# A change to a kernel

A Trainium2 kernel in raw Bass. Each change is traced through the code before it is run; then its result is given, and at the end why.

## The inputs

From the reference program:

~~~python
kernel_name = 'mk_early_fusion_embed_d1_tok_img768_r4_5ec75c'
~~~

The reference program's inputs, by name, type and shape:

~~~text
x: float32 [32, 3, 96, 96]
x_txt: int32 [32, 128]
mask_BS_i1_0: int32 [32, 128]
L0_tok_gamma: float32 [3840]
L0_tok_beta: float32 [3840]
L0_tok_W: float32 [3840, 192]
L0_tok_b: float32 [192]
L0_txt_emb_word: float32 [8000, 192]
L0_txt_emb_pos: float32 [1024, 192]
L0_txt_emb_ln_s: float32 [192]
L0_txt_emb_ln_b: float32 [192]
L0_txt_Wq: float32 [4, 192, 192]
L0_txt_bq: float32 [4, 192]
L0_txt_Wk: float32 [4, 192, 192]
L0_txt_bk: float32 [4, 192]
L0_txt_Wv: float32 [4, 192, 192]
L0_txt_bv: float32 [4, 192]
L0_txt_Wo: float32 [4, 192, 192]
L0_txt_bo: float32 [4, 192]
L0_txt_ln1_s: float32 [4, 192]
L0_txt_ln1_b: float32 [4, 192]
L0_txt_W1: float32 [4, 192, 768]
L0_txt_b1: float32 [4, 768]
L0_txt_W2: float32 [4, 768, 192]
L0_txt_b2: float32 [4, 192]
L0_txt_ln2_s: float32 [4, 192]
L0_txt_ln2_b: float32 [4, 192]
L0_attn_Wi: float32 [192, 384]
L0_attn_bi: float32 [384]
L0_attn_Wconv: float32 [192, 4]
L0_attn_bconv: float32 [192]
L0_attn_Wdt: float32 [192, 192]
L0_attn_bdt: float32 [192]
L0_attn_WB: float32 [192, 3072]
L0_attn_bB: float32 [3072]
L0_attn_WC: float32 [192, 3072]
L0_attn_bC: float32 [3072]
L0_attn_A_log: float32 [192, 16]
L0_attn_D: float32 [192]
L0_attn_Wo: float32 [192, 192]
L0_attn_bo: float32 [192]
L0_ffn_slot_params: float32 [192, 8, 4]
L0_ffn_scale: float32 []
L0_ffn_W_down: float32 [8, 192, 24]
L0_ffn_b_down: float32 [8, 24]
L0_ffn_W_up: float32 [8, 24, 192]
L0_ffn_b_up: float32 [8, 192]
~~~

## The kernel

This version passes the check below. Parts that the changes do not touch are left out, as marked.

~~~python
from contextlib import ExitStack
import numpy as np
import concourse.bass as bass
from concourse import mybir
ALU = mybir.AluOpType
ACT = mybir.ActivationFunctionType
# ... lines 7 to 12 stand in the diff
D1 = D - P
B = 32
S = 128
N_IMG = 36
T = N_IMG + S
# ... lines 18 to 22 left out
WIN = 64
N_PAD = WIN
EPS_TXT = 1e-12
EPS = 1e-5
# ... lines 27 to 32 stand in the diff
HID = 24
HEADS_OF_GROUP = [(0, 1, 8), (2, 3, 10), (4, 5, 9), (6, 7, 11)]
def text_encoder(nc, io, sem, H, consts):
    ident, ident_bf, band, half = (consts[k] for k in ("ident", "ident_bf", "band", "half"))
    with ExitStack() as ctx:
        def sb(name, shape, dt=F32):
            return ctx.enter_context(nc.sbuf_tensor(name, shape, dt))
        def psum(name, shape, dt=F32):
            return ctx.enter_context(nc.psum_tensor(name, shape, dt))
# ... lines 42 to 61 left out
        bank = [psum(f"txt_bank{i}", [P, 512]) for i in range(8)]
        def norm_rows(pool, chain, n, x, mean, var_eps, scale, shift, out):
            nc.gpsimd.tensor_tensor(rstd[:], var_eps, half[:], ALU.pow).then_inc(chain, 1)
            nc.gpsimd.tensor_tensor(ln_y[:, 0, :], x, mean.to_broadcast([P, D]), ALU.subtract).then_inc(chain, 1)
            pool.wait_ge(chain, n + 2)
            nc.gpsimd.tensor_tensor(ln_y[:, 1, :], ln_y[:, 0, :], rstd[:].to_broadcast([P, D]), ALU.mult).then_inc(chain, 1)
            pool.wait_ge(chain, n + 3)
            nc.gpsimd.tensor_tensor(ln_y[:, 2, :], ln_y[:, 1, :], scale, ALU.mult).then_inc(chain, 1)
            pool.wait_ge(chain, n + 4)
            return nc.gpsimd.tensor_tensor(out, ln_y[:, 2, :], shift, ALU.add)
        s_const = sem("txt_constants_set")
        with ExitStack() as emb_ctx:
            def tmp(name, shape, dt=F32):
                return emb_ctx.enter_context(nc.sbuf_tensor(name, shape, dt))
            ids = tmp("ids", [P, B], I32)
            ids_f = tmp("ids_f", [P, 3, B])
            rows_of = tmp("rows_of", [P, B], I32)
            pos = tmp("pos", [P, D])
            mask_i = tmp("mask_i", [P, B * S], I32)
            emb_s, emb_b = tmp("emb_s", [P, D]), tmp("emb_b", [P, D])
# ... lines 82 to 89 left out
            with nc.Block() as block:
# ... lines 91 to 98 left out
                def _(dve):
                    V = io["emb"].shape[0]
# ... lines 101 to 103 left out
                    nc.vector.tensor_scalar(ids_f[:, 1, :], ids_f[:, 0, :], 0.0, float(V),
                                            ALU.is_lt, ALU.mult).then_inc(s_dve, 1)
                    dve.wait_ge(s_dve, 2)
                    nc.vector.tensor_tensor(ids_f[:, 2, :], ids_f[:, 0, :], ids_f[:, 1, :], ALU.add).then_inc(s_dve, 1)
                    dve.wait_ge(s_dve, 3)
                    nc.vector.tensor_scalar(rows_of[:], ids_f[:, 2, :], 0.0, float(V - 1), ALU.max, ALU.min).then_inc(s_rows, 1)
# ... lines 110 to 113 left out
                    nc.vector.tensor_scalar(key_bias[:].rearrange("p b s -> p (b s)"), mask_i[:], 0.0, MASKED,
                                            ALU.is_le, ALU.mult).then_inc(s_dve, 1)
# ... lines 116 to 119 left out
                    for b in range(B):
                        if b >= 2:
                            dve.wait_ge(s_emb, b - 1)
                        nc.vector.tensor_tensor(xres[:, b % 2, :], H[:, b, :], pos[:], ALU.add).then_inc(s_dve, 1)
# ... lines 124 to 128 left out
                        nc.vector.tensor_scalar(var_eps[:, b % 2:b % 2 + 1], mv[:, b % 2, 1:2], EPS_TXT, None, ALU.add).then_inc(s_stat, 1)
# ... lines 130 to 166 left out
        with nc.Block() as block:
            @block.sync
            def _(sp):
                def load_attn(l):
                    for dst, src in ((wq0[:], io["wq"][l, 0:P]), (wq1[:], io["wq"][l, P:D + 1]),
# ... lines 172 to 176 left out
                        sp.dma_start(dst, src).then_inc(w_attn, 16)
                def load_ffn(l):
                    for dst, src in ((w10[:], io["w1"][l, 0:P]), (w11[:], io["w1"][l, P:D + 1]),
# ... lines 180 to 183 left out
                        sp.dma_start(dst, src).then_inc(w_ffn, 16)
# ... lines 185 to 327 left out
            def _(act):
                def copy_xT(g):
# ... lines 330 to 332 left out
                    nc.scalar.copy(hT1[0:D1, 0, :], bank[6][0:D1, S:2 * S]).then_inc(s_hT, 1)
# ... lines 334 to 336 left out
                def copy_oT(g):
                    act.wait_ge(s_oTp, g + 1)
                    nc.scalar.copy(oT0[:], bank[7][:, 0:S])
                    nc.scalar.copy(oT1[0:D1, :], bank[7][0:D1, S:2 * S]).then_inc(s_oTe, 1)
# ... lines 341 to 358 left out
                def ffn_copy(w, par):
                    act.wait_ge(f_T, w + 1)
                    nc.scalar.copy(hT0[:, par, :], bank[0][:, 0:S])
                    nc.scalar.copy(hT1[0:D1, par, :], bank[0][0:D1, S:2 * S]).then_inc(f_hT, 1)
# ... lines 363 to 387 left out
            def _(dve):
                def copy_x(u, done):
                    nc.vector.tensor_copy(xin[:], H[:, u, :]).then_inc(done, 1)
# ... lines 391 to 396 left out
                def residual(g, u):
                    dve.wait_ge(s_wo, g + 1)
                    dve.wait_ge(s_h, g)
                    nc.vector.tensor_tensor(xres[:, 0, :], bank[6][:, 256:256 + D], H[:, u, :], ALU.add).then_inc(s_xadd, 1)
# ... lines 401 to 406 left out
                    nc.vector.tensor_scalar(var_eps[:, 0:1], mv[:, 0, 1:2], EPS_TXT, None, ALU.add).then_inc(s_stat, 1)
                def attention_unit(l, u, first, last_unit, more_x):
# ... lines 409 to 427 left out
                    nc.vector.scalar_tensor_tensor(den[:, 0, :], pad_exp[:], float(N_PAD), O_BANK[:, :, DH], ALU.mult, ALU.add).then_inc(s_nc, 1)
# ... lines 429 to 432 left out
                    nc.vector.tensor_tensor(o_sb[:], O_BANK[:, :, 0:DH], den[:, 1, :].unsqueeze(2).to_broadcast([P, NH, DH]),
                                            ALU.mult).then_inc(s_norm, 1)
                    if not last_unit:
                        copy_v(g + 1)
                def ffn_residual(w, u, par, few):
# ... lines 438 to 440 left out
                    nc.vector.tensor_tensor(xres[:, par, :], bank[3][:, 0:D], H[:, u, :], ALU.add).then_inc(f_c, 1)
                    dve.wait_ge(f_c, 2 * w + 1)
                    nc.vector.tensor_tensor(xres[:, par, :], xres[:, par, :], b2_rows[:], ALU.add).then_inc(f_c, 1)
# ... lines 444 to 449 left out
                    nc.vector.tensor_scalar(var_eps[:, par:par + 1], mv[:, par, 1:2], EPS_TXT, None, ALU.add).then_inc(f_stat, 1)
# ... lines 451 to 495 left out
def text_layout(x):
# ... lines 497 to 513 left out
    return dict(
# ... lines 515 to 518 left out
        w1=with_bias(x["L0_txt_W1"], x["L0_txt_b1"]), w2=x["L0_txt_W2"], b2=x["L0_txt_b2"],
        ln1_s=x["L0_txt_ln1_s"], ln1_b=x["L0_txt_ln1_b"], ln2_s=x["L0_txt_ln2_s"], ln2_b=x["L0_txt_ln2_b"],
    )
def patch_embedding(nc, io, sem, H_img, consts):
    ident, half = consts["ident"], consts["half"]
    NP, WF, CH = 6, 3 * 18 * 18, 108
    NCH = WF // CH
    PD = 16 * 16 * 15
    with ExitStack() as ctx:
        def sb(name, shape, dt=F32):
            return ctx.enter_context(nc.sbuf_tensor(name, shape, dt))
# ... lines 530 to 535 left out
        mult = sb("tok_mult", [P, WF])
# ... lines 537 to 543 left out
        xT = sb("tok_xT", [CH, NCH, P])
        neg_mean = sb("tok_neg_mean", [P, 12])
        var = sb("tok_var", [P, 12])
# ... lines 547 to 563 left out
        with nc.Block() as block:
            @block.sync
            def _(sp):
                sp.dma_start(xw[0][:], io["tok_x"][0:P]).then_inc(s_x, 16)
                sp.dma_start(mult[:], io["tok_mult"].partition_broadcast(P)).then_inc(s_x, 16)
# ... lines 569 to 582 left out
            def _(dve):
# ... lines 584 to 586 left out
                nc.vector.tensor_tensor(beta_cols[:], b5[:].rearrange("p s c -> p (s c)").unsqueeze(2).to_broadcast([CH, 5 * NCH, P]),
                                        ones[:].unsqueeze(1).to_broadcast([CH, 5 * NCH, P]), ALU.mult).then_inc(s_bcol, 1)
                dve.wait_ge(s_x, 48)
                for k, (t, w) in enumerate(steps):
                    if k:
                        dve.wait_ge(s_junk, k)
                    nc.vector.tensor_tensor_reduce(v3(junk[0:rows[t]]), window(t, w), v3(mult[0:rows[t]]), -1.0 / PD, 0.0,
                                                   ALU.mult, ALU.add, neg_mean[0:rows[t], k:k + 1]).then_inc(s_junk, 1)
                dve.wait_ge(s_junk, 12)
                for s in range(5):
                    if s:
                        dve.wait_ge(s_gw, s)
                    for c in range(NCH):
                        if s == 0:
                            last = nc.vector.tensor_scalar(w_eff[:, c, :], w5[:, 0, c, :], g5[:, 0, c:c + 1], None, ALU.mult)
                        else:
                            last = nc.vector.scalar_tensor_tensor(w_eff[:, c, :], w5[:, s, c, :], g5[:, s, c:c + 1], w_eff[:, c, :], ALU.mult, ALU.add)
# ... lines 604 to 606 left out
                for k, (t, w) in enumerate(steps):
# ... lines 608 to 611 left out
                    nc.vector.tensor_tensor_reduce(junk[0:r], xc[0:r, k % 2], xm[0:r, k % 2], 1.0 / PD, 0.0,
                                                   ALU.mult, ALU.add, var[0:r, k:k + 1]).then_inc(s_vp, 1)
                    dve.wait_ge(s_vp, k + 1)
                    nc.vector.tensor_scalar(var_eps[0:r, k:k + 1], var[0:r, k:k + 1], EPS, None, ALU.add).then_inc(s_var, 1)
                    for q in range(2):
# ... lines 617 to 619 left out
                        nc.vector.tensor_copy(xT[:, 4 * q:4 * q + 4, 0:r], tb[q][0:CH, :].rearrange("p (c n) -> p c n", c=4)[:, :, 0:r]).then_inc(s_xT, 1)
                    dve.wait_ge(s_T, 3 * k + 3)
                    nc.vector.tensor_copy(xT[:, 8, 0:r], tb[2][0:CH, 0:r]).then_inc(s_xT, 1)
# ... lines 623 to 625 left out
                    nc.vector.scalar_tensor_tensor(tok_out[0:r, t, w, :], tb[3][0:r, 0:D], rstd[0:r, k:k + 1], const_rows[0:r],
                                                   ALU.mult, ALU.add).then_inc(s_out, 1)
            @block.scalar
            def _(act):
                for k, (t, w) in enumerate(steps):
# ... lines 631 to 641 left out
            def _(pool):
                for k, (t, w) in enumerate(steps):
# ... lines 644 to 647 left out
                    nc.gpsimd.tensor_tensor(xm[0:r, k % 2], xc[0:r, k % 2], mult[0:r], ALU.mult).then_inc(s_xm, 1)
# ... lines 649 to 652 left out
            def _(pe):
# ... lines 654 to 657 left out
                for k, (t, w) in enumerate(steps):
# ... lines 659 to 669 left out
                    for c in range(NCH):
                        if c % 4 == 0:
                            pe.wait_ge(s_xT, 3 * k + c // 4 + 1)
                        last = nc.tensor.matmul(tb[3][0:r, 0:D], xT[:, c, 0:r], w_eff[:, c, :], start=(c == 0), stop=(c == NCH - 1))
                    last.then_inc(s_mm, 1)
def tok_layout(x):
# ... lines 676 to 679 left out
    def spread(a):
# ... lines 681 to 683 left out
        for s, (dy, dx) in enumerate(shifts):
            out[s, :, dy:dy + 16, dx:dx + 16] = a[:, :, s].transpose(2, 0, 1, 3)
        return np.ascontiguousarray(out.reshape(5, 9, 108, n).transpose(2, 0, 1, 3))
    mult = np.zeros((3, 18, 18), np.float32)
    for dy, dx in shifts:
        mult[:, dy:dy + 16, dx:dx + 16] += 1
    return dict(tok_x=tok_x, tok_w5=spread(x["L0_tok_W"]), tok_g5=spread(x["L0_tok_gamma"][:, None])[..., 0],
                tok_b5=spread(x["L0_tok_beta"][:, None])[..., 0], tok_b=x["L0_tok_b"][None], tok_mult=mult.reshape(-1))
class Steps:
    def __init__(self, engine, semaphore, per, j):
        self.engine, self.semaphore, self.per, self.j, self.n = engine, semaphore, per, j, 0
    def done(self, instruction):
# ... lines 696 to 701 left out
W2T = 2 * T
W3T = 3 * T
def ssm_and_slots(nc, io, sem, H, H_img, consts):
    ident, half = consts["ident"], consts["half"]
# ... lines 706 to 713 stand in the diff
        a_neg = sb("a_neg", [P, 2, NS])
        wconv = sb("wconv", [P, 2, KC + 2])
        slots0, slots1 = sb("slots0", [P, SLOTS]), sb("slots1", [D1, SLOTS])
        xt0, xt1 = sb("xt0", [P, B, SLOTS]), sb("xt1", [D1 + 1, B, SLOTS])
        c_all = sb("c_all", [SLOTS, NPAIR, W2T])
        half4 = sb("half4", [P, 2, 4])
        pb = [ctx.enter_context(nc.psum_tensor(f"bank{i}", [P, 512], F32)) for i in range(8)]
        with ExitStack() as tmp:
            def t(name, shape):
                return tmp.enter_context(nc.sbuf_tensor(name, shape, F32))
            a_log = t("a_log", [P, 2, NS])
            raw0, raw1 = t("raw0", [P, SLOTS]), t("raw1", [D1, SLOTS])
# ... lines 726 to 731 stand in the diff
                @block.sync
                def _(sp):
                    for dst, src in ((raw0[:], io["slot_params"][0:P]), (raw1[:], io["slot_params"][P:D]),
                                     (scale[:], io["slot_scale"].partition_broadcast(P)), (a_log[:], io["a_log"])):
# ... lines 736 to 755 stand in the diff
                    for c, (raw, r) in enumerate(((raw0, P), (raw1, D1))):
                        nc.vector.tensor_tensor(sq[0:r, c], raw[:], raw[:], ALU.mult).then_inc(z_v, 1)
                    dve.wait_ge(z_v, 2)
                    nc.vector.tensor_reduce(nrm[:, 0], sq[:].rearrange("p c (n q) -> p c q n", n=NE), AX.X, ALU.add).then_inc(z_v, 1)
                    dve.wait_ge(z_a, 1)
                    nc.vector.tensor_scalar(a_neg[:], a_neg[:], -1.0, None, ALU.mult)
                    dve.wait_ge(z_p, 1)
                    nc.vector.tensor_scalar(nrm[:, 2], nrm[:, 1], 1e-6, None, ALU.add).then_inc(z_v, 1)
                    dve.wait_ge(z_v, 4)
                    nc.vector.reciprocal(nrm[:, 3], nrm[:, 2]).then_inc(z_v, 1)
                    dve.wait_ge(z_v, 5)
# ... lines 767 to 772 stand in the diff
                    nc.gpsimd.tensor_tensor(nrm[:, 1], nrm[:, 0], half4[:, 1, 0:1].unsqueeze(2).to_broadcast([P, 2, NP_]), ALU.pow).then_inc(z_p, 1)
        with ExitStack() as tmp:
            def t(name, shape):
                return tmp.enter_context(nc.sbuf_tensor(name, shape, F32))
# ... lines 777 to 779 left out
            xT0, xT1 = t("xT0", [P, W2T]), t("xT1", [D1 + 1, W2T])
            u_pad = t("u_pad", [P, 3, KC - 1 + T])
            conv = t("conv", [P, 2, 3, T])
            uc_n, uc1_n = t("uc_n", [P, 3, T]), t("uc1_n", [D1 + 1, W2T])
            ev_n = t("ev_n", [P, W3T])
# ... lines 785 to 791 stand in the diff
            inp = t("inp", [P, 2, W3T])
            state = t("state", [P, 2, W3T])
            cstate = t("cstate", [P, 2, W3T])
            y = t("y", [P, 2, W3T])
            yg, yg1 = t("yg", [P, W3T]), t("yg1", [D1 + 1, W2T])
            mv_b, sm = t("mv_b", [P, 4, 2]), t("sm", [P, 8, 4])
            zn_t, zn_i = t("zn_t", [P, 2, D]), t("zn_i", [N_IMG, 2, D])
            zT0, zT1 = t("zT0", [P, W2T]), t("zT1", [D1, W2T])
# ... lines 800 to 806 stand in the diff
            s_B, s_C, s_a, s_in, s_scan, s_cs, s_acc = (sem(n) for n in ("B_done", "C_done", "decay_ready", "input_ready", "scan_done", "cstate_ready", "y_added"))
            names = ("yg yg1 op h2 bn var pw zn T zT L mx e cd T3 ct dT x xt").split()
            K = {n: sem("back_" + n) for n in names}
            bd = sem("back_dve_steps")
# ... lines 811 to 813 left out
                return ap.rearrange("p (a t) -> p a t", a=3)
            with nc.Block() as block:
                @block.tensor
                def _(pe):
# ... lines 818 to 827 stand in the diff
                            c = s * T
                            nc.tensor.transpose(b0[:, c + N_IMG:c + T], z_t[:, s, 0:P], ident[:])
                            nc.tensor.transpose(b0[:, c:c + N_IMG], z_i[:, s, 0:P], ident[0:N_IMG, 0:N_IMG])
                            nc.tensor.transpose(b1[0:D1, c:c + N_IMG], z_i[:, s, P:D], ident[0:N_IMG, 0:N_IMG])
                            last = nc.tensor.transpose(b1[0:D1, c + N_IMG:c + T], z_t[:, s, P:D], ident[:])
                        last.then_inc(done, 1)
                    def front_T(j):
                        pe.wait_ge(F["xn"], j + 1)
                        pe.wait_ge(F["dt"], j)
                        pe.wait_ge(F["v"], j)
                        to_channels(pb[6], pb[7], xn_t, xn_i, F["T"])
                    def front_uv(j):
                        pe.wait_ge(F["xT"], j + 1)
                        mixed(pb[6], wi0, wi1, 0, xT0[:], xT1[:], F["U"])
                        mixed(pb[7], wi0, wi1, D, xT0[:], xT1[:], F["V"])
                    def front_dt(j):
                        pe.wait_ge(F["uc1"], j + 1)
                        pe.wait_ge(F["up"], j + 1)
                        mixed(pb[6], wdt0, wdt1, 0, uc_n[:].rearrange("p a t -> p (a t)")[:, 0:W2T], uc1_n[:], F["D"])
                    def back_op(j):
# ... lines 848 to 850 left out
                        for s in range(2):
                            c = s * T
                            nc.tensor.matmul(pb[4][:, s * D:(s + 1) * D], yg[:, c + N_IMG:c + T], wso0[:], start=True, stop=False)
                            nc.tensor.matmul(pb[4][:, s * D:(s + 1) * D], yg1[:, c + N_IMG:c + T], wso1[:], start=False, stop=True)
                            nc.tensor.matmul(pb[5][0:N_IMG, s * D:(s + 1) * D], yg[:, c:c + N_IMG], wso0[:], start=True, stop=False)
                            last = nc.tensor.matmul(pb[5][0:N_IMG, s * D:(s + 1) * D], yg1[:, c:c + N_IMG], wso1[:], start=False, stop=True)
                        last.then_inc(K["op"], 1)
                    def back_T(j):
                        pe.wait_ge(K["zn"], j + 1)
                        to_channels(pb[4], pb[5], zn_t, zn_i, K["T"])
                    def back_logits(j):
                        pe.wait_ge(K["zT"], j + 1)
                        for i in range(4):
                            s, c = i % 2, (i % 2) * T + (N_IMG if i < 2 else 0)
# ... lines 865 to 867 left out
                        nc.tensor.matmul(pb[5][0:SLOTS, 0:W2T], slots0[:], zT0[:], start=True, stop=False)
                        nc.tensor.matmul(pb[5][0:SLOTS, 0:W2T], slots1[:], zT1[:], start=False, stop=True).then_inc(K["L"], 1)
                    def back_T3(j):
                        pe.wait_ge(K["cd"], j + 1)
                        for i in range(4):
                            s, c = i % 2, (i % 2) * T + (N_IMG if i < 2 else 0)
# ... lines 874 to 877 left out
                    def back_x(j):
                        pe.wait_ge(K["ct"], j + 1)
                        pe.wait_ge(K["dT"], j + 1)
                        for s in range(2):
                            for m, (lo, hi) in enumerate(((0, P), (P, D))):
                                out = pb[4][0:hi - lo, m * 2 * SLOTS + s * SLOTS:m * 2 * SLOTS + (s + 1) * SLOTS]
                                nc.tensor.matmul(out, zn_t[:, s, lo:hi], d_tok[:, s, :], start=True, stop=False)
                                last = nc.tensor.matmul(out, zn_i[:, s, lo:hi], d_tok[0:N_IMG, 2 + s, :], start=False, stop=True)
                        last.then_inc(K["x"], 1)
                    def scan_steps(j, first, last_pair):
                        pe.wait_ge(s_uc, j + 1)
                        for n in range(NS):
                            m = NS * j + n
# ... lines 891 to 901 left out
                            if not last_pair:
                                if n == 3:
                                    front_T(j + 1)
                                if n == 4:
                                    front_uv(j + 1)
                                if n == 7:
# ... lines 908 to 917 stand in the diff
                    scan_steps(0, True, False)
                    with pe.Fori(1, NPAIR - 1) as j:
                        scan_steps(j, False, False)
                    scan_steps(NPAIR - 1, False, True)
# ... lines 922 to 924 left out
                def _(act):
                    def front_xT(j):
                        act.wait_ge(F["T"], j + 1)
                        act.wait_ge(F["V"], j)
                        nc.scalar.copy(xT0[:], pb[6][:, 0:W2T])
                        nc.scalar.copy(xT1[0:D1, :], pb[7][0:D1, 0:W2T]).then_inc(F["xT"], 1)
                    def front_up(j):
                        act.wait_ge(F["U"], j + 1)
                        act.wait_ge(F["conv"], j)
                        nc.scalar.copy(u_pad[:, :, KC - 1:], v3(pb[6][:, 0:W3T])).then_inc(F["up"], 1)
                        act.wait_ge(F["V"], j + 1)
                        act.wait_ge(s_sg, 2 * j)
                        nc.scalar.activation(ev_n[:], pb[7][:, 0:W3T], ACT.Exp, scale=-1.0).then_inc(F["v"], 1)
                    def front_uc1(j):
                        act.wait_ge(F["conv"], j + 1)
# ... lines 940 to 945 stand in the diff
                        nc.scalar.activation(sp_a[:], pb[6][:, 0:W3T], ACT.Abs).then_inc(fa, 1)
                        act.wait_ge(fa, 2 * j + 1)
# ... lines 948 to 958 stand in the diff
                        nc.scalar.copy(yg1[0:D1, 0:T], yg[0:D1, W2T:W3T])
                        nc.scalar.copy(yg1[0:D1, T:W2T], yg[D1:P, W2T:W3T]).then_inc(K["yg1"], 1)
                    def back_zT(j):
                        act.wait_ge(K["T"], j + 1)
                        nc.scalar.copy(zT0[:], pb[4][:, 0:W2T])
                        nc.scalar.copy(zT1[:], pb[5][0:D1, 0:W2T]).then_inc(K["zT"], 1)
                    def back_exp(j):
                        act.wait_ge(K["mx"], j + 1)
                        nc.scalar.activation(cexp[:, 1], cexp[:, 0], ACT.Exp)
                        for s in range(2):
                            last = nc.scalar.activation(dexp[:, 0, s * T:(s + 1) * T], pb[5][0:SLOTS, s * T:(s + 1) * T], ACT.Exp,
                                                        bias=dmax[:, 0, s:s + 1])
                        last.then_inc(K["e"], 1)
                    def back_ct(j):
                        act.wait_ge(K["T3"], j + 1)
                        nc.scalar.copy(c_all[:, bass.ds(j, 1), :], pb[4][0:SLOTS, 0:W2T].unsqueeze(1)).then_inc(K["ct"], 1)
                    def back_xt(j):
                        act.wait_ge(K["x"], j + 1)
                        nc.scalar.copy(xt0[:, bass.ds(2 * j, 2), :], pb[4][:, 0:2 * SLOTS].rearrange("p (s k) -> p s k", s=2))
# ... lines 978 to 984 stand in the diff
                            if not first:
                                if n == 2:
                                    back_yg1(j - 1)
                                if n == 6:
# ... lines 989 to 1018 left out
                def _(dve):
                    def rows_of(i, j, arrays):
                        return arrays[i // 2][:, 2 * j + i % 2, :], (P if i < 2 else N_IMG)
                    def statistics(j, bn, count, mv):
# ... lines 1023 to 1025 left out
                        last.then_inc(bn, 1)
                        dve.wait_ge(s_set, 1)
                        dve.wait_ge(bn, count)
# ... lines 1029 to 1032 left out
                    def normalise(j, mv, factor, z_t, z_i):
                        for i in range(4):
                            x, r = rows_of(i, j, (H, H_img))
                            z = (z_t, z_i)[i // 2][:, i % 2, :]
                            last = nc.vector.tensor_scalar(z, x, mv[0:r, i, 0:1], factor[0:r, i:i + 1], ALU.subtract, ALU.mult)
                        return last
                    def front_norm_a(j):
                        st = Steps(dve, fd, FD, j)
                        at_start = isinstance(j, int) and j == 0
                        st.done(statistics(j, F["bn0"] if at_start else F["bn"], 1 if at_start else j, mv_f))
                        st.wait()
                        nc.vector.tensor_scalar(ve_f[:], mv_f[:, :, 1], EPS, None, ALU.add).then_inc(F["var"], 1)
                    def front_norm_b(j):
                        dve.wait_ge(F["rs"], j + 1)
                        dve.wait_ge(F["T"], j)
                        normalise(j, mv_f, rs_f, xn_t, xn_i).then_inc(F["xn"], 1)
                    def front_conv(j):
# ... lines 1050 to 1056 stand in the diff
                            for seg, w in parts:
                                x = u_pad[:, seg, k:k + T]
                                out = uc_n[:, seg] if k == KC - 1 else conv[:, k % 2, seg]
                                if k == 0:
                                    st.done(nc.vector.tensor_scalar(out, x, wconv[:, w, 0:1], wconv[:, w, KC:KC + 1], ALU.mult, ALU.add))
                                else:
                                    st.wait(st.n - 1)
                                    last = nc.vector.scalar_tensor_tensor(out, x, wconv[:, w, k:k + 1], conv[:, (k - 1) % 2, seg],
                                                                          ALU.mult, ALU.add)
                                    if (k, w) == (KC - 1, 1):
                                        last.then_inc(F["conv"], 1)
                                    else:
                                        st.done(last)
                        dve.wait_ge(F["conv"], j + 1)
# ... lines 1071 to 1090 stand in the diff
                        dve.wait_ge(s_acc, NS * j + NS)
                        dve.wait_ge(s_sg, 2 * j + 2)
                        dve.wait_ge(K["op"], j)
                        nc.vector.tensor_tensor(yg[:], y[:, 1, :], sg[:, 1, :], ALU.mult).then_inc(K["yg"], 1)
                    def back_residual(j):
                        st = Steps(dve, bd, BD, j)
                        dve.wait_ge(K["op"], j + 1)
                        for i in range(4):
                            x, r = rows_of(i, j, (H, H_img))
                            last = nc.vector.tensor_tensor(x, pb[4 + i // 2][0:r, (i % 2) * D:(i % 2 + 1) * D], x, ALU.add)
# ... lines 1101 to 1103 left out
                        st.done(statistics(j, K["bn"], j + 1, mv_b))
                        st.wait()
                        nc.vector.tensor_scalar(sm[:, 0, :], mv_b[:, :, 1], EPS, None, ALU.add)
                        nc.vector.tensor_scalar(sm[:, 1, :], mv_b[:, :, 1], float(D), None, ALU.mult).then_inc(K["var"], 1)
                    def back_norm(j):
# ... lines 1109 to 1111 left out
                        st.done(nc.vector.tensor_tensor(sm[:, 4, :], sm[:, 2, :], sm[:, 3, :], ALU.mult))
                        st.wait()
                        st.done(nc.vector.tensor_scalar(sm[:, 5, :], sm[:, 4, :], 1e-6, None, ALU.add))
                        st.wait()
                        st.done(nc.vector.reciprocal(sm[:, 6, :], sm[:, 5, :]))
                        st.wait()
                        st.done(nc.vector.tensor_tensor(sm[:, 7, :], sm[:, 6, :], sm[:, 2, :], ALU.mult))
# ... lines 1119 to 1121 left out
                    def back_max(j):
# ... lines 1123 to 1126 left out
                        st.done(nc.vector.tensor_reduce(cmax[:, 0, :], logits, AX.X, ALU.max))
                        nc.vector.tensor_reduce(dmax[:, 0, :], pb[5][0:SLOTS, 0:W2T].rearrange("p (s t) -> p s t", s=2), AX.X, ALU.max, negate=True)
                        st.wait()
                        nc.vector.tensor_tensor(cexp[:, 0], logits, cmax[:, 0, :].unsqueeze(2).to_broadcast([P, 4, SLOTS]),
                                                ALU.subtract).then_inc(K["mx"], 1)
                    def back_softmax(j):
# ... lines 1133 to 1136 left out
                        st.done(nc.vector.tensor_reduce(cmax[:, 1, :], cexp[:, 1], AX.X, ALU.add))
                        st.done(nc.vector.tensor_reduce(dmax[:, 1, :], dview, AX.X, ALU.add))
                        st.wait(st.n - 1)
                        st.done(nc.vector.reciprocal(cmax[:, 2, :], cmax[:, 1, :]))
                        st.wait(st.n - 1)
                        st.done(nc.vector.reciprocal(dmax[:, 2, :], dmax[:, 1, :]))
                        st.wait(st.n - 1)
                        dve.wait_ge(K["T3"], j)
                        nc.vector.tensor_tensor(cexp[:, 2], cexp[:, 1], cmax[:, 2, :].unsqueeze(2).to_broadcast([P, 4, SLOTS]), ALU.mult)
                        st.wait()
                        nc.vector.tensor_tensor(dexp[:, 1, :].rearrange("p (s t) -> p s t", s=2), dview,
                                                dmax[:, 2, :].unsqueeze(2).to_broadcast([SLOTS, 2, T]), ALU.mult).then_inc(K["cd"], 1)
# ... lines 1149 to 1152 left out
                    def input_of(j, n):
                        m = NS * j + n
                        dve.wait_ge(s_B, m + 1)
                        nc.vector.tensor_tensor(inp[:, n % 2, :], pb[n % 2][:, 0:W3T], dtu[:], ALU.mult).then_inc(s_in, 1)
                    def scan_steps(j, first, last_pair):
                        take_dt(j)
                        dve.wait_ge(s_dtu, j + 1)
                        input_of(j, 0)
                        for n in range(NS):
                            m = NS * j + n
                            dve.wait_ge(s_a, m + 1)
                            dve.wait_ge(s_in, m + 1)
                            nc.vector.tensor_tensor_scan(state[:, n % 2, :], decay[:, n % 2].rearrange("p a t -> p (a t)"), inp[:, n % 2, :], 0.0,
                                                         ALU.mult, ALU.add).then_inc(s_scan, 1)
                            if n + 1 < NS:
                                input_of(j, n + 1)
                            dve.wait_ge(s_C, m + 1)
# ... lines 1170 to 1172 left out
                            nc.vector.tensor_tensor(cstate[:, n % 2, :], pb[2 + n % 2][:, 0:W3T], state[:, n % 2, :], ALU.mult).then_inc(s_cs, 1)
# ... lines 1174 to 1178 left out
                                if not first:
                                    back_yg(j - 1)
                                gate(j)
                            if not last_pair:
# ... lines 1183 to 1188 stand in the diff
                                    back_residual(j - 1)
                                if n == 4:
                                    back_norm(j - 1)
                                if n == 7:
                                    back_max(j - 1)
                                if n == 8:
                                    back_softmax(j - 1)
                                if n == 10:
                                    back_dtok(j - 1)
                    nc.vector.memset(mv_f[:], 1.0)
# ... lines 1199 to 1205 stand in the diff
                    dve.wait_ge(s_set, 1)
# ... lines 1207 to 1212 stand in the diff
                        scan_steps(j, False, False)
                    scan_steps(NPAIR - 1, False, True)
                    for piece in (back_yg, back_residual, back_norm, back_max, back_softmax, back_dtok):
                        piece(NPAIR - 1)
                @block.gpsimd
                def _(pool):
                    def front_rs(j):
                        pool.wait_ge(F["var"], j + 1)
                        pool.wait_ge(F["xn"], j)
                        nc.gpsimd.tensor_tensor(rs_f[:], ve_f[:], half4[:, 0, :], ALU.pow).then_inc(F["rs"], 1)
                    def back_pw(j):
                        pool.wait_ge(K["var"], j + 1)
# ... lines 1225 to 1227 left out
                    def scan_steps(j, first, last_pair):
                        for n in range(NS):
                            m = NS * j + n
# ... lines 1231 to 1235 left out
                            if n == 0:
                                pool.wait_ge(F["y0"], j + 1)
                                pool.wait_ge(s_acc, NS * j)
                                src = y0[:].rearrange("p a t -> p (a t)")
                            else:
                                pool.wait_ge(s_acc, m)
                                src = y[:, (n - 1) % 2, :]
                            if n == 1:
                                pool.wait_ge(K["yg"], j)
                            nc.gpsimd.tensor_tensor(y[:, n % 2, :], src, cstate[:, n % 2, :], ALU.add).then_inc(s_acc, 1)
# ... lines 1246 to 1252 left out
def slot_experts(nc, io, sem, H, H_img, xt0, xt1, c_all, pb):
    with ExitStack() as ctx:
        def sb(name, shape, dt=F32):
            return ctx.enter_context(nc.sbuf_tensor(name, shape, dt))
# ... lines 1257 to 1261 left out
        ct = sb("ct", [SLOTS, 2, W2T])
# ... lines 1263 to 1269 left out
        with nc.Block() as block:
            @block.sync
            def _(sp):
# ... lines 1273 to 1281 left out
                def store(j, par):
                    sp.wait_ge(o_sum, j + 1)
                    sp.dma_start(out[bass.ds(2 * j, 2), N_IMG:T, :].rearrange("b t d -> t b d"), out_t[:, par]).then_inc(o_st[par], 16)
# ... lines 1285 to 1291 left out
            def _(pe):
# ... lines 1293 to 1307 left out
                def product(j, par):
# ... lines 1309 to 1311 left out
                    for s in range(2):
                        rhs = y_slots[:, bass.ds(2 * j + s, 1), :].rearrange("k b d -> k (b d)")
                        c = s * T
                        nc.tensor.matmul(pb[2 * par][:, s * D:(s + 1) * D], ct[:, par, c + N_IMG:c + T], rhs, start=True, stop=True)
# ... lines 1316 to 1323 left out
            def _(act):
# ... lines 1325 to 1328 left out
                def copy_c(j, par):
                    if not (isinstance(j, int) and j < 2):
                        act.wait_ge(o_mm, j - 1)
                    nc.scalar.copy(ct[:, par, :], c_all[:, bass.ds(j, 1), :].rearrange("k a t -> k (a t)")).then_inc(o_ct, 1)
# ... lines 1333 to 1338 left out
            def _(dve):
# ... lines 1340 to 1343 left out
                def total(i, par):
# ... lines 1345 to 1349 left out
                    nc.vector.tensor_tensor(out_i[:, par], pb[2 * par + 1][0:N_IMG, 0:2 * D].rearrange("p (s d) -> p s d", s=2),
                                            H_img[:, bass.ds(2 * j, 2), :], ALU.add).then_inc(o_sum, 1)
# ... lines 1352 to 1354 left out
def ssm_layout(x):
    def bias_row(w, b):
        return np.concatenate([w, b[None]], axis=0)
    def mixed(a):
        return np.stack([a[:P], np.concatenate([a[P:], a[P:]])], axis=1)
# ... lines 1360 to 1362 left out
    wconv = np.concatenate([x["L0_attn_Wconv"], x["L0_attn_bconv"][:, None], x["L0_attn_D"][:, None]], axis=1)
    wd = np.concatenate([x["L0_ffn_W_down"], x["L0_ffn_b_down"][:, None, :]], axis=1).transpose(1, 0, 2)
    wu = np.concatenate([x["L0_ffn_W_up"], x["L0_ffn_b_up"][:, None, :]], axis=1).transpose(1, 0, 2)
    return dict(
        wi=bias_row(x["L0_attn_Wi"], x["L0_attn_bi"]), wdt=bias_row(x["L0_attn_Wdt"], x["L0_attn_bdt"]),
        wso=bias_row(x["L0_attn_Wo"], x["L0_attn_bo"]), wB=by_state(x["L0_attn_WB"], x["L0_attn_bB"]),
        wC=by_state(x["L0_attn_WC"], x["L0_attn_bC"]), a_log=mixed(x["L0_attn_A_log"]), wconv=mixed(wconv),
        slot_params=x["L0_ffn_slot_params"].reshape(D, SLOTS), slot_scale=x["L0_ffn_scale"].reshape(1),
        wd=wd, wu=wu)
def build(nc, io):
    with ExitStack() as ctx:
        def sb(name, shape, dt=F32):
            return ctx.enter_context(nc.sbuf_tensor(name, shape, dt))
        def sem(name):
            return ctx.enter_context(nc.semaphore(name))
# ... lines 1378 to 1400 left out
def kernel(**inputs):
# ... lines 1402 to 1408 left out
    io, feeds = {}, {}
    for name, a in arrays.items():
        a = np.ascontiguousarray(a)
        feeds[f"in_{name}"] = a
        io[name] = nc.dram_tensor(f"in_{name}", a.shape, mybir.dt.from_np(a.dtype), kind="ExternalInput").ap()
    io["out"] = nc.dram_tensor("out_h", (B, T, D), F32, kind="ExternalOutput").ap()
    io["scratch_tok"] = nc.dram_tensor("scratch_tok", (6 * B, 6 * D), F32, kind="Internal").ap()
    io["scratch_y"] = nc.dram_tensor("scratch_y", (P, NE * D), F32, kind="Internal").ap()
# ... lines 1417 to 1419 left out
~~~

## The check

Each version is built for the chip and then run in the instruction-level simulator with its race detector on. The run must end, and the outputs must be finite and agree with the reference within bounds. A version can fail by a data race, a semaphore race, a deadlock, NaN or inf, wrong values, a read of memory that it has not written, or a refusal by the build. The simulator fills memory that was never written with NaN and refuses most reads of bytes that still belong to an earlier tile. The race detector takes semaphore waits and drains, with what follows from them, as order. Queue order serves between TensorE's matmuls and transposes, except in the row-tile case below; on another engine it does not order a compute instruction's write after an earlier compute instruction's read, whatever the distance. It also counts as data races, when nothing orders them, two engines on one PSUM bank and 32-partition quadrant, reads included; two matmuls from different row tiles of one tiling mode into one bank and quadrant; and two Pool instructions in which different Q7 cores both read or both write the same 16 partitions, the cores being counted from each operand's start partition. A wait on an engine's compute instruction covers its earlier compute instructions. Most reads of SBUF or PSUM bytes last written under another tensor's name are refused, padding included.

## Change 1, to the kernel above

~~~diff
--- before.py
+++ after.py
@@ -7,6 +7,7 @@
 AX = mybir.AxisListType
 F32 = mybir.dt.float32
 BF16 = mybir.dt.bfloat16
+F16 = mybir.dt.float16
 I32 = mybir.dt.int32
 P = 128
 D = 192
@@ -27,6 +28,7 @@
 MASKED = -999292928.0
 NS = 16
 KC = 4
+W_SCALE = 64.0
 SLOTS = 32
 NE = 8
 NP_ = 4
@@ -706,8 +708,7 @@
     with ExitStack() as ctx:
         def sb(name, shape, dt=F32):
             return ctx.enter_context(nc.sbuf_tensor(name, shape, dt))
-        wB0, wB1 = sb("wB0", [P, NS, D]), sb("wB1", [D1 + 1, NS, D])
-        wC0, wC1 = sb("wC0", [P, NS, D]), sb("wC1", [D1 + 1, NS, D])
+        wB, wC = (sb(n, [P, 4, NS * D], F16) for n in ("wB", "wC"))
         wi0, wi1 = sb("wi0", [P, 2 * D]), sb("wi1", [D1 + 1, 2 * D])
         wdt0, wdt1 = sb("wdt0", [P, D]), sb("wdt1", [D1 + 1, D])
         wso0, wso1 = sb("wso0", [P, D]), sb("wso1", [D1 + 1, D])
@@ -726,6 +727,10 @@
             sq = t("sq", [P, 2, SLOTS])
             nrm = t("nrm", [P, 4, 2, NP_])
             scale = t("scale", [P, 1])
+            stage = t("stage", [P, 3, NS * D])
+            high = tmp.enter_context(nc.sbuf_tensor("high", [P, NS * D], F16))
+            low_rows = t("low_rows", [P, 1])
+            l_st, z_st, z_h, z_l, z_sc = sem("stage_loaded"), sem("stage_zeroed"), sem("high_ready"), sem("low_ready"), sem("stage_scaled")
             l_w, l_s = sem("ssm_weights_loaded"), sem("slots_loaded")
             z_v, z_p, z_a, z_set = sem("setup_dve"), sem("setup_pool"), sem("setup_act"), sem("setup_zeroed")
             with nc.Block() as block:
@@ -736,20 +741,35 @@
                         sp.dma_start(dst, src).then_inc(l_s, 16)
                     for dst, src in ((wconv[:], io["wconv"]), (wi0[:], io["wi"][0:P]), (wi1[:], io["wi"][P:D + 1]),
                                      (wdt0[:], io["wdt"][0:P]), (wdt1[:], io["wdt"][P:D + 1]),
-                                     (wso0[:], io["wso"][0:P]), (wso1[:], io["wso"][P:D + 1]),
-                                     (wB0[:], io["wB"][0:P]), (wB1[:], io["wB"][P:D + 1]),
-                                     (wC0[:], io["wC"][0:P]), (wC1[:], io["wC"][P:D + 1])):
+                                     (wso0[:], io["wso"][0:P]), (wso1[:], io["wso"][P:D + 1])):
                         sp.dma_start(dst, src).then_inc(l_w, 16)
-                    sp.wait_ge(l_w, 16 * 11)
+                    sp.wait_ge(z_st, 1)
+                    for i, name in enumerate(("wB", "wC")):
+                        sp.wait_ge(z_l, 2 * i)
+                        sp.wait_ge(z_h, 3 * i)
+                        w = io[name]
+                        for dst, src in ((stage[:, 0], w[0:P]), (stage[0:D1, 1], w[P:D]), (stage[D1:P, 1], w[P:D]),
+                                         (stage[0:D1, 2], w[P:D]), (stage[D1:D1 + 1, 2], w[D:D + 1]), (stage[96:97, 2], w[D:D + 1])):
+                            sp.dma_start(dst, src).then_inc(l_st, 16)
+                    sp.wait_ge(l_w, 16 * 7)
                 @block.scalar
                 def _(act):
                     act.wait_ge(l_s, 64)
                     nc.scalar.activation(a_neg[:], a_log[:], ACT.Exp).then_inc(z_a, 1)
+                    for i, w in enumerate((wB, wC)):
+                        act.wait_ge(z_sc, i + 1)
+                        nc.scalar.copy(w[:, 0], stage[:, 0]).then_inc(z_h, 1)
+                        nc.scalar.copy(w[:, 2], stage[:, 1]).then_inc(z_h, 1)
+                        act.wait_ge(z_l, 2 * i)
+                        nc.scalar.copy(high[:], stage[:, 2]).then_inc(z_h, 1)
                 @block.vector
                 def _(dve):
                     nc.vector.memset(half4[:, 0, :], -0.5)
                     nc.vector.memset(half4[:, 1, :], 0.5)
                     nc.vector.memset(xt1[:], 1.0)
+                    nc.vector.memset(stage[:, 2], 0.0).then_inc(z_st, 1)
+                    nc.vector.memset(low_rows[:], -1.0)
+                    nc.vector.memset(low_rows[D1:96], 0.0)
                     nc.vector.memset(sq[:], 0.0).then_inc(z_set, 1)
                     dve.wait_ge(z_set, 1)
                     dve.wait_ge(l_s, 64)
@@ -767,6 +787,13 @@
                     for c, (raw, slots, r) in enumerate(((raw0, slots0, P), (raw1, slots1, D1))):
                         nc.vector.scalar_tensor_tensor(slots[:].rearrange("p (n q) -> p n q", n=NE), raw[:].rearrange("p (n q) -> p n q", n=NE),
                                                        scale[0:r, 0:1], nrm[0:r, 3, c].unsqueeze(1).to_broadcast([r, NE, NP_]), ALU.mult, ALU.mult)
+                    for i, w in enumerate((wB, wC)):
+                        dve.wait_ge(l_st, 96 * (i + 1))
+                        nc.vector.tensor_scalar(stage[:], stage[:], W_SCALE, None, ALU.mult).then_inc(z_sc, 1)
+                        dve.wait_ge(z_sc, i + 1)
+                        dve.wait_ge(z_h, 3 * i + 3)
+                        nc.vector.tensor_tensor(w[:, 1], stage[:, 0], w[:, 0], ALU.subtract).then_inc(z_l, 1)
+                        nc.vector.scalar_tensor_tensor(w[:, 3], high[:], low_rows[:, 0:1], stage[:, 2], ALU.mult, ALU.add).then_inc(z_l, 1)
                 @block.gpsimd
                 def _(pool):
                     pool.wait_ge(z_v, 3)
@@ -785,7 +812,7 @@
             sp_a, sp_e, sp_l = t("sp_a", [P, W3T]), t("sp_e", [P, W3T]), t("sp_l", [P, W3T])
             dt_n = t("dt_n", [P, W3T])
             y0 = t("y0", [P, 3, T])
-            uc, uc1 = t("uc", [P, W3T]), t("uc1", [D1 + 1, W2T])
+            u16, u16_n = (tmp.enter_context(nc.sbuf_tensor(n, [P, 4, W2T], F16)) for n in ("u16", "u16_n"))
             dt, dtu = t("dt", [P, 3, T]), t("dtu", [P, W3T])
             sg = t("sg", [P, 2, W3T])
             decay = t("decay", [P, 2, 3, T])
@@ -800,7 +827,7 @@
             cmax, cexp = t("cmax", [P, 3, 4]), t("cexp", [P, 3, 4, SLOTS])
             dmax, dexp = t("dmax", [SLOTS, 3, 2]), t("dexp", [SLOTS, 2, W2T])
             d_tok = t("d_tok", [P, 4, SLOTS])
-            names = ("bn bn0 var rs xn T xT U V up v conv uc1 D l dt y0").split()
+            names = ("bn bn0 var rs xn T xT U V up v conv uc1 hi lo D l dt y0").split()
             F = {n: sem("front_" + n) for n in names}
             fd, fa = sem("front_dve_steps"), sem("front_act_steps")
             s_uc, s_dt, s_dtu, s_sg = sem("uc_ready"), sem("dt_ready"), sem("dtu_ready"), sem("sigmoid_ready")
@@ -818,10 +845,19 @@
                     def mixed(bank, w0, w1, c0, x0, x1, done):
                         nc.tensor.matmul(bank[:, 0:W2T], w0[:, c0:c0 + P], x0, start=True, stop=False)
                         nc.tensor.matmul(bank[:, 0:W2T], w1[:, c0:c0 + P], x1, start=False, stop=True)
-                        for s in range(2):
-                            out = bank[D1 * s:D1 * s + D1, W2T:W3T]
-                            nc.tensor.matmul(out, w0[:, c0 + P:c0 + D], x0[:, s * T:(s + 1) * T], start=True, stop=False)
-                            last = nc.tensor.matmul(out, w1[:, c0 + P:c0 + D], x1[:, s * T:(s + 1) * T], start=False, stop=True)
+                        for k, (w, x) in enumerate(((w0, x0), (w1, x1))):
+                            for s in range(2):
+                                last = nc.tensor.matmul(bank[D1 * s:D1 * s + D1, W2T:W3T], w[:, c0 + P:c0 + D], x[:, s * T:(s + 1) * T],
+                                                        start=(k == 0), stop=(k == 1))
+                        last.then_inc(done, 1)
+                    def mixed_halves(bank, w, n, done):
+                        passes = ((0, 0, P), (1, 0, P), (0, 1, P), (2, 2, P), (3, 3, 97))
+                        for k, (a, b, r) in enumerate(passes):
+                            nc.tensor.matmul(bank[:, 0:W2T], w[0:r, a, n * D:n * D + P], u16[0:r, b, :], start=(k == 0), stop=(k == 4))
+                        for k, (a, b, r) in enumerate(passes):
+                            for s in range(2):
+                                last = nc.tensor.matmul(bank[D1 * s:D1 * s + D1, W2T:W3T], w[0:r, a, n * D + P:(n + 1) * D],
+                                                        u16[0:r, b, s * T:(s + 1) * T], start=(k == 0), stop=(k == 4))
                         last.then_inc(done, 1)
                     def to_channels(b0, b1, z_t, z_i, done):
                         for s in range(2):
@@ -908,10 +944,10 @@
                                     front_dt(j + 1)
                             if n >= 2 or not first:
                                 pe.wait_ge(s_in, m - 1)
-                            mixed(pb[n % 2], wB0[:, n, :], wB1[:, n, :], 0, uc[:, 0:W2T], uc1[:], s_B)
+                            mixed_halves(pb[n % 2], wB, n, s_B)
                             if n >= 2 or not first:
                                 pe.wait_ge(s_cs, m - 1)
-                            mixed(pb[2 + n % 2], wC0[:, n, :], wC1[:, n, :], 0, uc[:, 0:W2T], uc1[:], s_C)
+                            mixed_halves(pb[2 + n % 2], wC, n, s_C)
                     front_T(0)
                     front_uv(0)
                     front_dt(0)
@@ -940,6 +976,11 @@
                         act.wait_ge(F["D"], j)
                         nc.scalar.copy(uc1_n[0:D1, 0:T], uc_n[0:D1, 2, :])
                         nc.scalar.copy(uc1_n[0:D1, T:W2T], uc_n[D1:P, 2, :]).then_inc(F["uc1"], 1)
+                        act.wait_ge(F["uc1"], j + 1)
+                        act.wait_ge(s_uc, j)
+                        nc.scalar.copy(u16_n[:, 0, :], uc_n[:, 0:2, :].rearrange("p a t -> p (a t)"))
+                        nc.scalar.copy(u16_n[0:D1, 2, :], uc1_n[0:D1, :])
+                        nc.scalar.copy(u16_n[0:D1, 3, :], uc1_n[0:D1, :]).then_inc(F["hi"], 1)
                     def front_softplus(j):
                         act.wait_ge(F["D"], j + 1)
                         act.wait_ge(F["dt"], j)
@@ -948,11 +989,6 @@
                         nc.scalar.activation(sp_e[:], sp_a[:], ACT.Exp, scale=-1.0).then_inc(fa, 1)
                         act.wait_ge(fa, 2 * j + 2)
                         nc.scalar.activation(sp_l[:], sp_e[:], ACT.Ln, bias=1.0).then_inc(F["l"], 1)
-                    def take_uc(j):
-                        act.wait_ge(F["uc1"], j + 1)
-                        act.wait_ge(s_C, NS * j)
-                        nc.scalar.copy(uc[:], uc_n[:].rearrange("p a t -> p (a t)"))
-                        nc.scalar.copy(uc1[0:D1, :], uc1_n[0:D1, :]).then_inc(s_uc, 1)
                     def back_yg1(j):
                         act.wait_ge(K["yg"], j + 1)
                         act.wait_ge(K["op"], j)
@@ -978,7 +1014,6 @@
                         nc.scalar.copy(xt1[0:D1, bass.ds(2 * j, 2), :],
                                        pb[4][0:D1, 2 * SLOTS:4 * SLOTS].rearrange("p (s k) -> p s k", s=2)).then_inc(K["xt"], 1)
                     def scan_steps(j, first, last_pair):
-                        take_uc(j)
                         act.wait_ge(s_dt, j + 1)
                         for n in range(NS):
                             m = NS * j + n
@@ -1050,7 +1085,7 @@
                         st = Steps(dve, fd, FD, j)
                         st.n = 1
                         dve.wait_ge(F["up"], j + 1)
-                        dve.wait_ge(s_uc, j)
+                        dve.wait_ge(F["hi"], j)
                         dve.wait_ge(F["D"], j)
                         parts = ((slice(0, 2), 0), (slice(2, 3), 1))
                         for k in range(KC):
@@ -1071,20 +1106,29 @@
                         if not (isinstance(j, int) and j == 0):
                             dve.wait_ge(s_acc, NS * j - NS + 1)
                         for seg, w in parts:
-                            last = nc.vector.tensor_scalar(y0[:, seg], uc_n[:, seg], wconv[:, w, KC + 1:KC + 2], None, ALU.mult)
+                            last = nc.vector.tensor_scalar(y0[:, seg], uc_n[:, seg], wconv[:, w, KC + 1:KC + 2], W_SCALE, ALU.mult, ALU.mult)
                         last.then_inc(F["y0"], 1)
                     def front_dt(j):
                         dve.wait_ge(F["l"], j + 1)
                         nc.vector.scalar_tensor_tensor(dt_n[:], pb[6][:, 0:W3T], 0.0, sp_l[:], ALU.max, ALU.add).then_inc(F["dt"], 1)
+                    def front_low(j):
+                        dve.wait_ge(F["hi"], j + 1)
+                        dve.wait_ge(F["D"], j + 1)
+                        nc.vector.tensor_tensor(u16_n[:, 1, :], uc_n[:, 0:2, :].rearrange("p a t -> p (a t)"), u16_n[:, 0, :], ALU.subtract)
+                        nc.vector.tensor_tensor(u16_n[D1:P, 2, :], uc1_n[0:D1, :], u16_n[0:D1, 3, :], ALU.subtract).then_inc(F["lo"], 1)
                     def take_dt(j):
+                        dve.wait_ge(F["lo"], j + 1)
+                        dve.wait_ge(s_C, NS * j)
+                        nc.vector.tensor_copy(u16[:].rearrange("p a t -> p (a t)"), u16_n[:].rearrange("p a t -> p (a t)")).then_inc(s_uc, 1)
                         dve.wait_ge(F["dt"], j + 1)
                         dve.wait_ge(F["y0"], j + 1)
                         dve.wait_ge(s_a, NS * j)
                         nc.vector.tensor_copy(dt[:].rearrange("p a t -> p (a t)"), dt_n[:]).then_inc(s_dt, 1)
-                        nc.vector.tensor_tensor(dtu[:], dt_n[:], uc_n[:].rearrange("p a t -> p (a t)"), ALU.mult).then_inc(s_dtu, 1)
+                        nc.vector.scalar_tensor_tensor(dtu[:], dt_n[:], 1.0 / W_SCALE, uc_n[:].rearrange("p a t -> p (a t)"),
+                                                       ALU.mult, ALU.mult).then_inc(s_dtu, 1)
                     def gate(j):
                         dve.wait_ge(F["v"], j + 1)
-                        nc.vector.tensor_scalar(sg[:, 0, :], ev_n[:], 1.0, None, ALU.add).then_inc(s_sg, 1)
+                        nc.vector.tensor_scalar(sg[:, 0, :], ev_n[:], 1.0, W_SCALE, ALU.add, ALU.mult).then_inc(s_sg, 1)
                         dve.wait_ge(s_sg, 2 * j + 1)
                         nc.vector.reciprocal(sg[:, 1, :], sg[:, 0, :]).then_inc(s_sg, 1)
                     def back_yg(j):
@@ -1183,6 +1227,7 @@
                                 if n == 5:
                                     front_conv(j + 1)
                                 if n == 8:
+                                    front_low(j + 1)
                                     front_dt(j + 1)
                             if not first:
                                 if n == 3:
@@ -1199,7 +1244,7 @@
                     nc.vector.memset(mv_b[:], 1.0)
                     nc.vector.memset(xT1[:], 1.0)
                     nc.vector.memset(uc1_n[:], 1.0)
-                    nc.vector.memset(uc1[:], 1.0)
+                    nc.vector.memset(u16_n[:], 1.0)
                     nc.vector.memset(yg1[:], 1.0)
                     nc.vector.memset(u_pad[:], 0.0)
                     nc.vector.memset(decay[:], 0.0).then_inc(s_set, 1)
@@ -1207,6 +1252,7 @@
                     front_norm_a(0)
                     front_norm_b(0)
                     front_conv(0)
+                    front_low(0)
                     front_dt(0)
                     scan_steps(0, True, False)
                     with dve.Fori(1, NPAIR - 1) as j:
~~~

### Trace

1. Hunks in diff order.
- Constants: `F16` and `W_SCALE = 64.0` are added.
- SSM weights: `wB0/wB1/wC0/wC1` become `wB, wC` `[P, 4, NS*D]` F16.
- Setup scratch: adds `stage [P,3,NS*D]`, `high`, `low_rows [P,1]` and semaphores `l_st, z_st, z_h, z_l, z_sc`.
- Setup SP: `l_w` falls to 7 transfers, and two rounds of six transfers go into `stage`. ACT makes the high halves. DVE adds memsets, scaling and the low halves.
- SSM scratch: `uc, uc1` become `u16, u16_n` `[P,4,W2T]` F16. `hi, lo` are added to `F`.
- PE: `mixed` is reordered, and `mixed_halves` serves B and C.
- ACT: `front_uc1` makes high halves and `take_uc` goes.
- DVE: `front_conv` waits on `F["hi"]`; `front_low` is new; `take_dt`, `y0`, `dtu` and `gate` carry the scale; `u16_n` is memset.

2. Setup counts. Six transfers times 16 is 96, and `dve.wait_ge(l_st, 96 * (i + 1))` asks 96, then 192. Round 1 is issued only after `z_l >= 2` and `z_h >= 3`, so both low-half reads and all three ACT reads of `stage` have finished. The waits on `l_st` therefore cannot be met by a mixed set of transfers. `l_w` has 7 entries in its list, matching `16 * 7`.

3. Setup buffers. In round 0 DVE scales `stage` and raises `z_sc` to 1. ACT writes `w[:,0]`, `w[:,2]` and `high`, taking `z_h` to 3. DVE waits 3, reads `w[:,0]` and `high`, and takes `z_l` to 2. In round 1 ACT overwrites `high` after `act.wait_ge(z_l, 2)`. No cycle appears, since SP needs only round 0 products.

4. Could padding rows be NaN? `memset(stage[:, 2], 0.0).then_inc(z_st, 1)` precedes the loads through `sp.wait_ge(z_st, 1)`. Rows 0 to 63 are loaded, as are 64 and 96; the others stay 0 times 64. `stage[:,0]` and `stage[:,1]` are loaded on all 128 partitions. All bytes are written.

5. The new constant column:
`nc.vector.memset(low_rows[:], -1.0)`
`nc.vector.memset(low_rows[D1:96], 0.0)`
The first writes partitions 0 to 127 of one fp32 column. The second writes partitions 64 to 95 of the same column. Both are VectorE instructions. Is there an order between the writes? Neither carries an increment, and no wait or drain stands between them. The next increment is `z_set` on the `sq` memset, after both, and `dve.wait_ge(z_set, 1)` orders only the later read. Queue order is granted by the check to TensorE; waits and drains are what it takes elsewhere. The passing code guards write-only overlaps too: `junk` in the patch embedding is overwritten per step with `dve.wait_ge(s_junk, k)` although nothing printed reads it. The Trainium skill's VectorE page warns that the DRAIN between vector instructions is not a data-visibility fence. It does not measure write after write. Partitions 64 to 95 thus have two unordered writes.

6. Does another line close step 5? The preceding increment `z_st` is on the stage memset, before the first `low_rows` write, and DVE does not wait on it there. It closes nothing.

7. Low-half algebra. Passes `(0,0,P),(1,0,P),(0,1,P)` give high·high, low·high, high·low for channels 0 to 127. `(2,2,P)` uses duplicated high weights against `[u_hi; u_lo]`. `(3,3,97)`: rows 0 to 63 are weight low against u_hi; row 64 has `low_rows` 0, giving the scaled bias; row 96 has -1, giving its residue. `u16_n` rows 64 and up of block 3 stay 1.0 from the memset. Correct, provided row 64 holds 0.

8. Scale. B carries 64, and `dtu` carries 1/64. C carries 64, `y0` is multiplied by 64, and `gate` forms 1/(64(1+e)). The factors cancel. The omitted half products are about 2^-22 relative.

9. PSUM order in `mixed_halves`. After the first full-width group, columns 328 to 491 are opened for s=0 on partitions 0 to 63, then s=1 on 64 to 127. Can the second start clear the first's bits? The Trainium skill's PSUM page says clearing covers the bank times the quadrants written: quadrants 2 and 3, against 0 and 1. They are disjoint. Row counts 128, 97 and 65 from partition 0 use the same full row tile. The same reasoning holds for `mixed`.

10. `u16_n` reuse. For j=0 the DVE memset precedes `F["conv"]`, which ACT awaits. For j=1, ACT waits `s_uc >= 1`, so `take_dt(0)` has read `u16_n` before ACT rewrites it. `front_low(1)` waits `F["hi"] >= 2`, which follows that `s_uc` wait, so its DVE write is ordered after the DVE copy's read. At j=15, `hi` 16 and `s_uc` 15 repeat this.

11. `u16` reuse. `take_dt(j)` waits `s_C >= 16j`, meaning 0, 16, and 240 at the last pair; PE's earlier reads are done. PE waits `s_uc >= j + 1`. Ordered.

12. `uc_n` and `uc1_n` after `take_uc` went. `front_conv(j)` waits `F["hi"] >= j` for ACT's reads and `F["D"] >= j` for PE's. DVE's own `front_low` and `dtu` reads precede `dve.wait_ge(s_dtu, j)`, taken in the preceding pair. ACT's rewrite of `uc1_n` follows `F["conv"] >= j + 1`, which is behind all of them. Closed.

13. Operand legality. `u16_n[D1:P, 2, :]` starts at 64 while both inputs start at 0; both SBUF inputs share a quadrant. F16 matmul operands agree in type and accumulate to fp32 PSUM. The transfers into `stage[:, 0]` have a two-dimensional destination, where the old destination had three dimensions; `by_state` is left out and how the builder compares shapes cannot be settled from it, so it is a residual risk for H.

14. Space. Weights stay at 49152 bytes (4·12288 before, 2·24576 after). `uc`+`uc1` were 1968+1312; the halves are 2·2624, growth 1968. Setup scratch of 36864+6144 is released before the scan scratch. Printed tensors outside the scan scratch: `H` and `H_img` 49152, weights 49152, `wi` 3072, `wdt` and `wso` 3072, `xt` 8192, `c_all` 20992, small ones 464, total 134096. Scan scratch is about 73800. With roughly 1300 of constants this is near 209200 against about 212800. Some declarations are left out, so the total is not exact, but it appears to fit.

15. Weighing. Arithmetic, rotation of `u16`, semaphore counts and PSUM groups close. The fault met first is in setup: two overlapping VectorE memsets of `low_rows` with no wait between. It is present on every schedule if write after write on one engine counts, as the `junk` waits indicate. The shape of the stage transfers is a lesser risk. The forecast is a data race on `low_rows[64:96]`.

Verdict before the run: it fails with a data race (chance of passing: 42 in 100).

### Result

The version failed with a data race.

~~~text
RaceCondition: Single-core race (core 0)
WRITE(low_rows) without proper synchronization with prior op WRITE(low_rows) which is DVE instruction #3373, but this WRITE is only synchronized with DVE instructions through #3368.
Prior Instruction I-3036 : DVE Memset out=[dt.float32@low_rows_set:[[1, 128], [1, 1]]] mode=Const constant=3212836864 
Current Instruction I-3037 : DVE Memset out=[dt.float32@low_rows_set+64:[[1, 32], [1, 1]]] mode=Const constant=0 
~~~

## Trying a fix

Step 5 found it: I-3036 fills all 128 partitions of low_rows and I-3037 rewrites 32 from 64, while DVE order reaches only #3368, short of #3373. Disjoint memsets remove the second write; z_set still orders the read. No other new memset pair overlaps unordered.

~~~diff
--- before.py
+++ after.py
@@ -769,5 +769,6 @@
                     nc.vector.memset(xt1[:], 1.0)
                     nc.vector.memset(stage[:, 2], 0.0).then_inc(z_st, 1)
-                    nc.vector.memset(low_rows[:], -1.0)
+                    nc.vector.memset(low_rows[0:D1], -1.0)
+                    nc.vector.memset(low_rows[96:P], -1.0)
                     nc.vector.memset(low_rows[D1:96], 0.0)
                     nc.vector.memset(sq[:], 0.0).then_inc(z_set, 1)
~~~

Partitions 0 to 63, 64 to 95 and 96 to 127 are each written once, with the same values. The increment of z_set follows all three memsets, so no count changes, and no bytes are added. The build already finished, which removes the doubts about transfer shapes and space. What remains is a later race or a numerical error that the stop in setup hid; stage, u16_n and u16 appear ordered, so a pass is likely. Chance of passing: 85 in 100.

The patched version passed the check.

The run confirms that three disjoint memsets of `low_rows` pass the check, with the rest of the change in place; the patched version was not run on a chip. The patch cures the reported race: no byte of `low_rows` is written twice by these memsets and the values are the same. It adds no wait and costs one more VectorE instruction. No part of the change is given up.

## Why change 1 failed

The message reports that I-3037 writes bytes of `low_rows` that I-3036 wrote, without an order between them: no wait or drain orders the two memsets, and the race detector does not take VectorE queue order in its place. Before the change there was no `low_rows`.

On a chip, the held model of the Trainium skill's VectorE page speaks against harm. The two outputs start in quadrants 0 and 2, so the second memset is held until every earlier Vector instruction has finished. By that model only the checker objects; not run on a chip.

The trace in hindsight. The forecast was right. Step 5 decided it, and step 6 correctly found that `z_st` closes nothing. Recounting gives 96 and 192 for `l_st`, 7 transfers for `l_w`, columns 328 to 491 and 1968 bytes of growth. Step 14 lists `H` and `H_img` among the printed tensors, but their declarations stand in left-out lines. The patched version's pass settles the doubts of steps 13 and 14, which rested partly on left-out lines: the stage transfers build and the space suffices. Step 5 took the write-after-write rule by inference, with the `junk` waits as support, and the message bears it out for this pair. Step 5 left the chip side open, though the held rule on the VectorE page covers two outputs starting in quadrants 0 and 2.

To carry over. When a change lets one VectorE instruction rewrite bytes that an earlier one wrote, check that a wait or a drain orders the two writes, or make the ranges disjoint, even when a later wait protects the reader.
